# First version of a three-phase cross-attention block: weight preparation, a software-pipelined attention loop over 64 sequence pairs, and a GELU feed-forward loop, all with hand-placed semaphores

A Trainium2 kernel in raw Bass, reviewed for correctness before it was run.

## The reference

~~~python
import numpy as np
import jax
import jax.numpy as jnp
def _softmax(x, axis=-1):
    return jax.nn.softmax(x, axis=axis)
def _gelu(x):
    return jax.nn.gelu(x, approximate=True)
def _silu(x):
    return jax.nn.silu(x)
def _sigmoid(x):
    return jax.nn.sigmoid(x)
def _layernorm(x, axis=-1, eps=1e-05):
    m = jnp.mean(x, axis=axis, keepdims=True)
    v = jnp.var(x, axis=axis, keepdims=True)
    return (x - m) / jnp.sqrt(v + eps)
def _scatter_add(tgt, idx, src, axis=0):
    return tgt.at[idx].add(src)
def _segment_sum(src, seg, n):
    return jax.ops.segment_sum(src, seg, n)
kernel_name = 'mk_xattn_seq_d1_seqx_r8_836d87'
def setup_inputs(seed: int=0):
    np.random.seed(seed)
    _w = jnp.asarray
    def _rec_inputs():
        import jax
        import jax.numpy as jnp
        _rk = jax.random.key(seed)
        x = -0.0002928 + 1 * jax.random.normal(jax.random.fold_in(_rk, 1), (128, 64, 128), jnp.float32)
        _lenS = 64 - jax.random.randint(jax.random.fold_in(_rk, 7), (128,), 0, max(1, 64 // 4) + 1, jnp.int32)
        _lenS2 = 64 - jax.random.randint(jax.random.fold_in(_rk, 8), (128,), 0, max(1, 64 // 4) + 1, jnp.int32)
        _ctx_1024P = jax.random.normal(jax.random.fold_in(_rk, 11), (128, 16, 128), jnp.float32)
        _ctx_1024c = jax.random.dirichlet(jax.random.fold_in(_rk, 511), 0.3 * jnp.ones((16,), jnp.float32), (128, 64))
        _ctx_1024t = jnp.einsum('bsk,bkd->bsd', _ctx_1024c, _ctx_1024P)
        _ctx_1024t = _ctx_1024t * jax.lax.rsqrt(jnp.mean(jnp.square(_ctx_1024t)) + 1e-12) * 0.953939
        ctx_1024 = 4.13588e-05 + 0.999923 * (_ctx_1024t + 0.3 * jax.random.normal(jax.random.fold_in(_rk, 611), (128, 64, 128), jnp.float32))
        return (x, ctx_1024)
    x, ctx_1024 = _rec_inputs()
    def _L0_xattn_setup():
        import jax, jax.numpy as jnp
        import numpy as np
        DIM = 128
        HEADS = 16
        D_HEAD = 64
        INNER = HEADS * D_HEAD
        FF_INNER = 4 * DIM
        def _block(x, context, Wq, Wk, Wv, Wo, bo, W1, b1, W2, b2):
            B, Lq, _ = x.shape
            scale = 1.0 / np.sqrt(D_HEAD).astype(np.float32)
            q = (x @ Wq).reshape(B, Lq, HEADS, D_HEAD)
            k = (context @ Wk).reshape(B, -1, HEADS, D_HEAD)
            v = (context @ Wv).reshape(B, -1, HEADS, D_HEAD)
            sim = jnp.einsum('bqhd,bkhd->bhqk', q, k) * scale
            attn = jax.nn.softmax(sim, axis=-1)
            out = jnp.einsum('bhqk,bkhd->bqhd', attn, v).reshape(B, Lq, INNER)
            x = out @ Wo + bo + x
            h = jax.nn.gelu(x @ W1 + b1, approximate=False)
            return h @ W2 + b2 + x
        key = jax.random.key(seed)
        ks = jax.random.split(key, 12)
        s = lambda fan_in: 1.0 / np.sqrt(fan_in)
        x = jax.random.normal(ks[0], (4, 128, DIM), dtype=jnp.float32)
        context = jax.random.normal(ks[1], (4, 256, DIM), dtype=jnp.float32)
        Wq = jax.random.normal(ks[2], (DIM, INNER), dtype=jnp.float32) * s(DIM)
        Wk = jax.random.normal(ks[3], (DIM, INNER), dtype=jnp.float32) * s(DIM)
        Wv = jax.random.normal(ks[4], (DIM, INNER), dtype=jnp.float32) * s(DIM)
        Wo = jax.random.normal(ks[5], (INNER, DIM), dtype=jnp.float32) * s(INNER)
        bo = jax.random.normal(ks[6], (DIM,), dtype=jnp.float32) * 0.01
        W1 = jax.random.normal(ks[7], (DIM, FF_INNER), dtype=jnp.float32) * s(DIM)
        b1 = jax.random.normal(ks[8], (FF_INNER,), dtype=jnp.float32) * 0.01
        W2 = jax.random.normal(ks[9], (FF_INNER, DIM), dtype=jnp.float32) * s(FF_INNER)
        b2 = jax.random.normal(ks[10], (DIM,), dtype=jnp.float32) * 0.01
        return {'x': x, 'context': context, 'Wq': Wq, 'Wk': Wk, 'Wv': Wv, 'Wo': Wo, 'bo': bo, 'W1': W1, 'b1': b1, 'W2': W2, 'b2': b2}
    _L0_xattn_all = _L0_xattn_setup()
    _L0_xattn_in = {k: v for k, v in _L0_xattn_all.items() if k in ('Wq', 'Wk', 'Wv', 'Wo', 'bo', 'W1', 'b1', 'W2', 'b2')}
    del _L0_xattn_all
    return {'x': x, 'ctx_1024': ctx_1024, 'L0_xattn_Wq': _L0_xattn_in['Wq'], 'L0_xattn_Wk': _L0_xattn_in['Wk'], 'L0_xattn_Wv': _L0_xattn_in['Wv'], 'L0_xattn_Wo': _L0_xattn_in['Wo'], 'L0_xattn_bo': _L0_xattn_in['bo'], 'L0_xattn_W1': _L0_xattn_in['W1'], 'L0_xattn_b1': _L0_xattn_in['b1'], 'L0_xattn_W2': _L0_xattn_in['W2'], 'L0_xattn_b2': _L0_xattn_in['b2']}
def reference(x, ctx_1024, L0_xattn_Wq, L0_xattn_Wk, L0_xattn_Wv, L0_xattn_Wo, L0_xattn_bo, L0_xattn_W1, L0_xattn_b1, L0_xattn_W2, L0_xattn_b2):
    import jax
    import jax.numpy as jnp
    def _L0_xattn_ref(x, context, Wq, Wk, Wv, Wo, bo, W1, b1, W2, b2):
        import jax, jax.numpy as jnp
        import numpy as np
        DIM = 128
        HEADS = 16
        D_HEAD = 64
        INNER = HEADS * D_HEAD
        FF_INNER = 4 * DIM
        def _block(x, context, Wq, Wk, Wv, Wo, bo, W1, b1, W2, b2):
            B, Lq, _ = x.shape
            scale = 1.0 / np.sqrt(D_HEAD).astype(np.float32)
            q = (x @ Wq).reshape(B, Lq, HEADS, D_HEAD)
            k = (context @ Wk).reshape(B, -1, HEADS, D_HEAD)
            v = (context @ Wv).reshape(B, -1, HEADS, D_HEAD)
            sim = jnp.einsum('bqhd,bkhd->bhqk', q, k) * scale
            attn = jax.nn.softmax(sim, axis=-1)
            out = jnp.einsum('bhqk,bkhd->bqhd', attn, v).reshape(B, Lq, INNER)
            x = out @ Wo + bo + x
            h = jax.nn.gelu(x @ W1 + b1, approximate=False)
            return h @ W2 + b2 + x
        return _block(x, context, Wq, Wk, Wv, Wo, bo, W1, b1, W2, b2)
    x = _L0_xattn_ref(x, ctx_1024, L0_xattn_Wq, L0_xattn_Wk, L0_xattn_Wv, L0_xattn_Wo, L0_xattn_bo, L0_xattn_W1, L0_xattn_b1, L0_xattn_W2, L0_xattn_b2)
    return x
_drawn_inputs = setup_inputs
def setup_inputs(seed=0):
    import zlib
    import numpy as np
    out = dict(_drawn_inputs(seed))
    spreads = {}
    factors = {'L0_xattn_bo': 6.166, 'L0_xattn_b1': 8.0, 'L0_xattn_b2': 6.88}
    for name, (base, spread) in spreads.items():
        noise = np.random.default_rng([zlib.crc32(name.encode()), seed]).standard_normal(out[name].shape)
        drawn = base * np.exp(spread * noise) if base else spread * noise
        out[name] = jnp.asarray(drawn.astype(out[name].dtype))
    for name, factor in factors.items():
        out[name] = (out[name] * factor).astype(out[name].dtype)
    return out
~~~

## The kernel

A first version; none has passed the check yet.

The kernel folds Wv and Wo into one matrix per head. It then runs attention over pairs of 64-token sequences, with zero-padded keys so that two heads share one score matmul. Projections and the feed-forward use split hi/lo float32r products for near-fp32 accuracy, while scores and attention stay in fp32. In the attention phase each step scores and projects pair p, finishes pair p-1, and prepares q or k for the next group. Counting semaphores with closed-form targets link the engines, and the first and last rounds are peeled out of the loops.

~~~python
from contextlib import ExitStack
import concourse.bass as bass
from concourse import mybir
FP32 = mybir.dt.float32
FP32R = mybir.dt.float32r
ALU = mybir.AluOpType
ACT = mybir.ActivationFunctionType
AX = mybir.AxisListType
def cross_attention_block(nc, x, context, wq, wk, wv, wo, bo, w1, b1, w2, b2, out):
    sequences, length, dim = x.shape
    inner = wq.shape[1]
    ff = w1.shape[1]
    d_head = 64
    P = 128
    HP = inner // P
    FC = ff // P
    tokens = sequences * length
    PAIRS = tokens // P
    GROUPS = PAIRS // 2
    GT = 2 * P
    HALF = HP // 2
    BANK = 512
    SCALE = float(d_head) ** -0.5
    ROUNDS = PAIRS // 4
    FT = 4 * P
    FSTEPS = tokens // FT
    x_rows = x.rearrange("b l d -> (b l) d").rearrange("(t p) d -> p t d", p=P)
    c_rows = context.rearrange("b l d -> (b l) d").rearrange("(t p) d -> p t d", p=P)
    out_rows = out.rearrange("b l d -> (b l) d").rearrange("(t p) d -> p t d", p=P)
    with ExitStack() as outer:
        def sb(name, shape, dt=FP32, to=outer):
            return to.enter_context(nc.sbuf_tensor(name, shape, dt))
        def sem(name, to=outer):
            return to.enter_context(nc.semaphore(name))
        bank = [outer.enter_context(nc.psum_tensor(f"bank{n}", [P, BANK], FP32)) for n in range(8)]
        ident = sb("ident", [P, P])
        wq_hi, wq_lo = sb("wq_hi", [P, inner], FP32R), sb("wq_lo", [P, inner], FP32R)
        wk_hi, wk_lo = sb("wk_hi", [P, inner], FP32R), sb("wk_lo", [P, inner], FP32R)
        vo_hi, vo_lo = sb("vo_hi", [P, 2, HP, dim], FP32R), sb("vo_lo", [P, 2, HP, dim], FP32R)
        w1_hi, w1_lo = sb("w1_hi", [P, ff], FP32R), sb("w1_lo", [P, ff], FP32R)
        w2_hi, w2_lo = sb("w2_hi", [P, FC, dim], FP32R), sb("w2_lo", [P, FC, dim], FP32R)
        bo_all = sb("bo_all", [P, 2, dim])
        b1_col, b2_col = sb("b1_col", [P, FC]), sb("b2_col", [P, 1])
        x1 = sb("x1", [P, PAIRS, dim])
        with ExitStack() as ctx:
            wq_f, wk_f, wv_f = (sb(n, [P, inner], to=ctx) for n in ("wq_f", "wk_f", "wv_f"))
            wo_f, wvT = sb("wo_f", [P, HP, dim], to=ctx), sb("wvT", [P, HP, dim], to=ctx)
            w1_f, w2_f = sb("w1_f", [P, ff], to=ctx), sb("w2_f", [P, FC, dim], to=ctx)
            loaded = [sem(f"loaded{n}", ctx) for n in range(4)]
            zeroed, ident_ready = sem("zeroed", ctx), sem("ident_ready", ctx)
            turned, wvT_ready, vo_ready = sem("turned", ctx), sem("wvT_ready", ctx), sem("vo_ready", ctx)
            rounded, split = sem("rounded", ctx), sem("split", ctx)
            with nc.Block() as block:
                @block.sync
                def _(sp):
                    sp.dma_start(wv_f[:, :], wv).then_inc(loaded[0], 16)
                    sp.dma_start(wo_f[:, :, :], wo.rearrange("(h p) n -> p h n", p=P)).then_inc(loaded[0], 16)
                    sp.dma_start(wq_f[:, :], wq).then_inc(loaded[1], 16)
                    sp.dma_start(wk_f[:, :], wk).then_inc(loaded[1], 16)
                    sp.dma_start(w1_f[:, :], w1).then_inc(loaded[2], 16)
                    sp.dma_start(w2_f[:, :, :], w2.rearrange("(c p) n -> p c n", p=P)).then_inc(loaded[2], 16)
                    for n in range(2):
                        sp.dma_start(bo_all[:, n, :], bo.partition_broadcast(P)).then_inc(loaded[3], 16)
                    with nc.allow_non_contiguous_dma(reason="512 biases, once"):
                        sp.dma_start(b1_col[:, :], b1.rearrange("(c p) -> p c", p=P)).then_inc(loaded[3], 16)
                        sp.dma_start(b2_col[:, :], b2.rearrange("(p o) -> p o", o=1)).then_inc(loaded[3], 16)
                    sp.wait_ge(loaded[3], 64)
                @block.gpsimd
                def _(pool):
                    nc.gpsimd.memset(ident[:, :], 0.0).then_inc(zeroed, 1)
                    pool.wait_ge(zeroed, 1)
                    nc.gpsimd.affine_select(out=ident[:, :], in_=ident[:, :], compare_op=ALU.not_equal,
                                            fill=1.0, base=0, pattern=[[-1, P]],
                                            channel_multiplier=1).then_inc(ident_ready, 1)
                @block.tensor
                def _(pe):
                    pe.wait_ge(loaded[0], 32)
                    pe.wait_ge(ident_ready, 1)
                    for h in range(HP):
                        last = nc.tensor.transpose(bank[h // 4][:, (h % 4) * P:(h % 4 + 1) * P],
                                                   wv_f[:, h * P:(h + 1) * P], ident[:, :])
                    last.then_inc(turned, 1)
                    pe.wait_ge(wvT_ready, 1)
                    for h in range(HP):
                        for odd in range(2):
                            r = slice(odd * d_head, (odd + 1) * d_head)
                            last = nc.tensor.matmul(bank[2 + 2 * odd + h // 4][:, (h % 4) * P:(h % 4 + 1) * P],
                                                    wvT[r, h, :], wo_f[r, h, :], start=True, stop=True)
                    last.then_inc(vo_ready, 1)
                @block.scalar
                def _(act):
                    act.wait_ge(turned, 1)
                    for n in range(2):
                        last = nc.scalar.activation(wvT[:, 4 * n:4 * n + 4, :], bank[n][:, :].rearrange(
                            "p (h n) -> p h n", h=4), ACT.Copy)
                    last.then_inc(wvT_ready, 1)
                    act.wait_ge(loaded[1], 32)
                    nc.scalar.activation(wq_hi[:, :], wq_f[:, :], ACT.Copy).then_inc(rounded, 1)
                    nc.scalar.activation(wk_hi[:, :], wk_f[:, :], ACT.Copy).then_inc(rounded, 1)
                    act.wait_ge(loaded[2], 32)
                    nc.scalar.activation(w1_hi[:, :], w1_f[:, :], ACT.Copy).then_inc(rounded, 1)
                    nc.scalar.activation(w2_hi[:, :, :], w2_f[:, :, :], ACT.Copy).then_inc(rounded, 1)
                    act.wait_ge(vo_ready, 1)
                    for n in range(4):
                        nc.scalar.activation(vo_hi[:, n // 2, 4 * (n % 2):4 * (n % 2) + 4, :],
                                             bank[2 + n][:, :].rearrange("p (h n) -> p h n", h=4),
                                             ACT.Copy).then_inc(rounded, 1)
                @block.vector
                def _(dve):
                    dve.wait_ge(loaded[1], 32)
                    dve.wait_ge(loaded[2], 32)
                    dve.wait_ge(rounded, 4)
                    nc.vector.tensor_tensor(wq_lo[:, :], wq_f[:, :], wq_hi[:, :].bitcast(FP32), ALU.subtract)
                    nc.vector.tensor_tensor(wk_lo[:, :], wk_f[:, :], wk_hi[:, :].bitcast(FP32), ALU.subtract)
                    nc.vector.tensor_tensor(w1_lo[:, :], w1_f[:, :], w1_hi[:, :].bitcast(FP32), ALU.subtract)
                    nc.vector.tensor_tensor(w2_lo[:, :, :], w2_f[:, :, :], w2_hi[:, :, :].bitcast(FP32),
                                            ALU.subtract)
                    for n in range(4):
                        hs = slice(4 * (n % 2), 4 * (n % 2) + 4)
                        dve.wait_ge(rounded, 5 + n)
                        last = nc.vector.tensor_tensor(
                            vo_lo[:, n // 2, hs, :], bank[2 + n][:, :].rearrange("p (h n) -> p h n", h=4),
                            vo_hi[:, n // 2, hs, :].bitcast(FP32), ALU.subtract)
                    last.then_inc(split, 1)
                    dve.wait_ge(split, 1)
        with ExitStack() as ctx:
            xt_in = [sb(f"x_in{n}", [P, 2, dim], to=ctx) for n in range(2)]
            ct_in = [sb(f"c_in{n}", [P, 2, dim], to=ctx) for n in range(2)]
            xT_hi = [sb(f"xT_hi{n}", [P, GT], FP32R, ctx) for n in range(2)]
            xT_lo = [sb(f"xT_lo{n}", [P, GT], FP32R, ctx) for n in range(2)]
            cT_hi = [sb(f"cT_hi{n}", [P, 2, 3 * length], FP32R, ctx) for n in range(2)]
            cT_lo = [sb(f"cT_lo{n}", [P, 2, 3 * length], FP32R, ctx) for n in range(2)]
            qT = [sb(f"qT{n}", [P, HP, GT], to=ctx) for n in range(2)]
            kT = [sb(f"kT{n}", [P, HP, 2, 4, length], to=ctx) for n in range(2)]
            cvo = [sb(f"cvo{n}", [P, 2, HP, dim], to=ctx) for n in range(2)]
            probs = [sb(f"probs{n}", [P, 2 * HP, length], to=ctx) for n in range(2)]
            probsT = [sb(f"probsT{n}", [P, HP, P], to=ctx) for n in range(2)]
            top = [sb(f"top{n}", [P, 2 * HP], to=ctx) for n in range(2)]
            total = [sb(f"total{n}", [P, 2 * HP], to=ctx) for n in range(2)]
            inverse = [sb(f"inverse{n}", [P, 2 * HP], to=ctx) for n in range(2)]
            score_bank, proj_bank, turn_bank, out_bank = bank[0:2], bank[2:6], bank[6], bank[7]
            arrived = [sem(f"arrived{n}", ctx) for n in range(2)]
            kT_zeroed = sem("kT_zeroed", ctx)
            inputs_turned = sem("inputs_turned", ctx)
            hi_ready = sem("hi_ready", ctx)
            lo_ready = sem("lo_ready", ctx)
            bias_added = sem("bias_added", ctx)
            proj_ready = sem("proj_ready", ctx)
            proj_act = sem("proj_act", ctx)
            proj_dve = sem("proj_dve", ctx)
            scores_ready = sem("scores_ready", ctx)
            top_ready = sem("top_ready", ctx)
            shifted = sem("shifted", ctx)
            exp_ready = sem("exp_ready", ctx)
            total_ready = sem("total_ready", ctx)
            inverse_ready = sem("inverse_ready", ctx)
            probs_ready = sem("probs_ready", ctx)
            probs_turned = sem("probs_turned", ctx)
            probsT_act = sem("probsT_act", ctx)
            probsT_dve = sem("probsT_dve", ctx)
            out_ready = sem("out_ready", ctx)
            out_added = sem("out_added", ctx)
            def proj_made(p, n):
                return 8 * p + 8 + n + 1
            def taken_by_act(p, n):
                return 6 * p + 8 + (n + 1 if n < 2 else n - 1)
            def taken_by_dve(p, n):
                return 2 * p + (n - 1)
            with nc.Block() as block:
                @block.sync
                def _(sp):
                    for g in range(2):
                        sp.dma_start(xt_in[g][:, :, :], x_rows[:, 2 * g:2 * g + 2, :]).then_inc(arrived[g], 16)
                        sp.dma_start(ct_in[g][:, :, :], c_rows[:, 2 * g:2 * g + 2, :]).then_inc(arrived[g], 16)
                    with sp.Fori(1, ROUNDS) as i:
                        for n in range(2):
                            sp.wait_ge(inputs_turned, 2 * i + n - 1)
                            sp.wait_ge(bias_added, 2 * i + n - 1)
                            at = i * 4 + 2 * n
                            sp.dma_start(xt_in[n][:, :, :], x_rows[:, bass.ds(at, 2), :]).then_inc(arrived[n], 16)
                            sp.dma_start(ct_in[n][:, :, :], c_rows[:, bass.ds(at, 2), :]).then_inc(arrived[n], 16)
                @block.gpsimd
                def _(pool):
                    def add_bias(i, n):
                        pool.wait_ge(arrived[n], 32 * i + 32)
                        nc.gpsimd.tensor_tensor(x1[:, bass.ds(i * 4 + 2 * n, 2), :], xt_in[n][:, :, :],
                                                bo_all[:, :, :], ALU.add).then_inc(bias_added, 1)
                    def normalise(i, j):
                        p = 4 * i + j
                        for h in range(2):
                            s = slice(h * HP, (h + 1) * HP)
                            v = probs[j % 2][:, s, :]
                            pool.wait_ge(exp_ready, 2 * p + h + 1)
                            pool.wait_ge(inverse_ready, 2 * p + h + 1)
                            nc.gpsimd.tensor_tensor(
                                v, v, inverse[j % 2][:, s].unsqueeze(2).broadcast_to([P, HP, length]),
                                ALU.mult).then_inc(probs_ready, 1)
                    for n in range(2):
                        nc.gpsimd.memset(kT[n][:, :, :, :, :], 0.0).then_inc(kT_zeroed, 1)
                    for n in range(2):
                        add_bias(0, n)
                    with pool.Fori(0, ROUNDS - 1) as i:
                        for j in range(4):
                            normalise(i, j)
                            if j % 2:
                                add_bias(i + 1, j // 2)
                    for j in range(4):
                        normalise(ROUNDS - 1, j)
                @block.tensor
                def _(pe):
                    def turn_inputs(i, n, p):
                        pe.wait_ge(arrived[n], 32 * i + 32)
                        if not isinstance(p, int) or p >= 0:
                            pe.wait_ge(probsT_dve, p)
                        else:
                            pe.wait_ge(lo_ready, 2 * i + n)
                        for s, t in enumerate((xt_in[n][:, 0, :], xt_in[n][:, 1, :],
                                               ct_in[n][:, 0, :], ct_in[n][:, 1, :])):
                            last = nc.tensor.transpose(turn_bank[:, s * P:(s + 1) * P], t, ident[:, :])
                        last.then_inc(inputs_turned, 1)
                    def make_qk(p, group, n, which, bank_no):
                        hi, lo = (wq_hi, wq_lo) if which == 0 else (wk_hi, wk_lo)
                        if which == 0:
                            in_hi, in_lo = xT_hi[n][:, :], xT_lo[n][:, :]
                        else:
                            in_hi, in_lo = cT_hi[n][:, :, 0:P], cT_lo[n][:, :, 0:P]
                        to = proj_bank[bank_no]
                        for h in range(2):
                            cols = slice((2 * bank_no + h) * P, (2 * bank_no + h + 1) * P)
                            o = to[:, h * GT:(h + 1) * GT]
                            o = o if which == 0 else o.rearrange("p (t n) -> p t n", t=2)
                            nc.tensor.matmul(o, hi[:, cols], in_hi, start=True, stop=False)
                            nc.tensor.matmul(o, hi[:, cols], in_lo, start=False, stop=False)
                            last = nc.tensor.matmul(o, lo[:, cols], in_hi, start=False, stop=True)
                        last.then_inc(proj_ready, 1)
                    def scores(i, j):
                        p, g = 4 * i + j, j // 2
                        for h in range(HP):
                            if h % HALF == 0 and (not isinstance(p, int) or p > 0):
                                pe.wait_ge(shifted, 2 * p - 1 + h // HALF)
                            if j % 2 == 0 and h % 2 == 0:
                                pe.wait_ge(proj_act, taken_by_act(p - 1, 4 + h // 2)
                                           if not isinstance(p, int) or p > 0 else 4 + h // 2 + 1)
                            for b in range(2):
                                at = (j % 2) * P + b * length
                                last = nc.tensor.matmul(
                                    score_bank[h // HALF][b * length:(b + 1) * length,
                                                          (h % HALF) * P:(h % HALF + 1) * P],
                                    qT[g][:, h, at:at + length],
                                    kT[g][:, h, j % 2, 2 * b:2 * b + 2, :].rearrange("p s k -> p (s k)"),
                                    start=True, stop=True)
                            if h % HALF == HALF - 1:
                                last.then_inc(scores_ready, 1)
                    def make_cvo(i, j):
                        p, g = 4 * i + j, j // 2
                        pe.wait_ge(hi_ready, 2 * i + g + 1)
                        pe.wait_ge(lo_ready, 2 * i + g + 1)
                        for n in range(4):
                            odd, hs = n // 2, slice(4 * (n % 2), 4 * (n % 2) + 4)
                            pe.wait_ge(proj_act, taken_by_act(p - 1, 4 + n))
                            rows = slice(odd * length, odd * length + P)
                            c_hi, c_lo = cT_hi[g][:, j % 2, rows], cT_lo[g][:, j % 2, rows]
                            w_hi = vo_hi[:, odd, hs, :].rearrange("p h n -> p (h n)")
                            w_lo = vo_lo[:, odd, hs, :].rearrange("p h n -> p (h n)")
                            nc.tensor.matmul(proj_bank[n][:, :], c_hi, w_hi, start=True, stop=False)
                            nc.tensor.matmul(proj_bank[n][:, :], c_hi, w_lo, start=False, stop=False)
                            nc.tensor.matmul(proj_bank[n][:, :], c_lo, w_hi, start=False,
                                             stop=True).then_inc(proj_ready, 1)
                    def turn_probs(p, buf, h, input_groups):
                        pe.wait_ge(probs_ready, 2 * p + h + 1)
                        if h == 0:
                            pe.wait_ge(lo_ready, input_groups)
                            if not isinstance(p, int) or p > 0:
                                pe.wait_ge(probsT_dve, p)
                        else:
                            pe.wait_ge(probsT_act, p + 1)
                        for n in range(HALF):
                            at = 2 * (h * HALF + n)
                            last = nc.tensor.transpose(
                                turn_bank[:, n * P:(n + 1) * P],
                                probs[buf][:, at:at + 2, :].rearrange("p s k -> p (s k)"), ident[:, :])
                        last.then_inc(probs_turned, 1)
                    def attend(p, buf):
                        pe.wait_ge(probsT_act, p + 1)
                        pe.wait_ge(probsT_dve, p + 1)
                        pe.wait_ge(proj_act, taken_by_act(p, 1))
                        pe.wait_ge(proj_dve, taken_by_dve(p, 3))
                        if not isinstance(p, int) or p > 0:
                            pe.wait_ge(out_added, p)
                        for h in range(HP):
                            for b in range(2):
                                rows = slice(b * length, (b + 1) * length)
                                last = nc.tensor.matmul(out_bank[rows, 0:dim], probsT[buf][:, h, rows],
                                                        cvo[buf][:, b, h, :], start=h == 0, stop=h == HP - 1)
                        last.then_inc(out_ready, 1)
                    def step(i, j, more):
                        p, g = 4 * i + j, j // 2
                        ahead = more or j < 2
                        scores(i, j)
                        make_cvo(i, j)
                        seen = 2 * i + g + 2 if more or j < 2 else 2 * i + 2
                        before = not isinstance(p, int) or p > 0
                        if before:
                            turn_probs(p - 1, (j + 1) % 2, 0, seen)
                        for n in range(2):
                            if ahead:
                                qk_bank(i, j, n)
                        if before:
                            turn_probs(p - 1, (j + 1) % 2, 1, seen)
                        for n in range(2, 4):
                            if ahead:
                                qk_bank(i, j, n)
                        if before:
                            attend(p - 1, (j + 1) % 2)
                        if more and j % 2:
                            turn_inputs(i + 1, g, p)
                    def qk_bank(i, j, n):
                        p, g = 4 * i + j, j // 2
                        pe.wait_ge(hi_ready, 2 * i + g + 2)
                        pe.wait_ge(lo_ready, 2 * i + g + 2)
                        if n < 2:
                            pe.wait_ge(proj_act, taken_by_act(p, n))
                        else:
                            pe.wait_ge(proj_dve, taken_by_dve(p, n))
                        make_qk(p, None, (g + 1) % 2, j % 2, n)
                    turn_inputs(0, 0, -2)
                    for which in range(2):
                        for n in range(4):
                            if which == 0:
                                pe.wait_ge(hi_ready, 1)
                                pe.wait_ge(lo_ready, 1)
                            else:
                                pe.wait_ge(proj_act, n + 1)
                            make_qk(None, None, 0, which, n)
                    turn_inputs(0, 1, -1)
                    pe.wait_ge(kT_zeroed, 2)
                    for j in range(4):
                        step(0, j, True)
                    with pe.Fori(1, ROUNDS - 1) as i:
                        for j in range(4):
                            step(i, j, True)
                    for j in range(4):
                        step(ROUNDS - 1, j, False)
                    turn_probs(PAIRS - 1, 1, 0, GROUPS)
                    turn_probs(PAIRS - 1, 1, 1, GROUPS)
                    attend(PAIRS - 1, 1)
                @block.scalar
                def _(act):
                    def round_inputs(i, n):
                        act.wait_ge(inputs_turned, 2 * i + n + 1)
                        c = turn_bank[:, GT:2 * GT].rearrange("p (t n) -> p t n", t=2)
                        nc.scalar.activation(xT_hi[n][:, :], turn_bank[:, 0:GT], ACT.Copy)
                        nc.scalar.activation(cT_hi[n][:, :, 0:P], c, ACT.Copy)
                        nc.scalar.activation(cT_hi[n][:, :, P:P + length], c[:, :, 0:length],
                                             ACT.Copy).then_inc(hi_ready, 1)
                    def take_q(n, bank_no, made):
                        act.wait_ge(proj_ready, made)
                        nc.scalar.activation(qT[n][:, 2 * bank_no:2 * bank_no + 2, :],
                                             proj_bank[bank_no][:, :].rearrange("p (h t) -> p h t", h=2),
                                             ACT.Copy).then_inc(proj_act, 1)
                    def take_k(n, bank_no, made):
                        act.wait_ge(proj_ready, made)
                        k = kT[n][:, 2 * bank_no:2 * bank_no + 2, :, :, :].rearrange("p h t s k -> p (h t) s k")
                        src = proj_bank[bank_no][:, :].rearrange("p (m s k) -> p m s k", s=2, k=length)
                        nc.scalar.activation(k[0:d_head, :, 0:4:3, :], src[0:d_head], ACT.Copy)
                        nc.scalar.activation(k[d_head:P, :, 1:3, :], src[d_head:P],
                                             ACT.Copy).then_inc(proj_act, 1)
                    def exponentials(i, j, h):
                        p = 4 * i + j
                        v = probs[j % 2][:, h * HP:(h + 1) * HP, :]
                        act.wait_ge(shifted, 2 * p + h + 1)
                        nc.scalar.activation(v, v, ACT.Exp, scale=SCALE).then_inc(exp_ready, 1)
                    def take_cvo(i, j, n):
                        p = 4 * i + j
                        act.wait_ge(proj_ready, proj_made(p, n))
                        src = proj_bank[n][:, :].rearrange("p (h n) -> p h n", h=4)
                        nc.scalar.activation(cvo[j % 2][0:length, 0, 4 * n:4 * n + 4, :], src[0:length], ACT.Copy)
                        nc.scalar.activation(cvo[j % 2][length:P, 1, 4 * n:4 * n + 4, :], src[length:P],
                                             ACT.Copy).then_inc(proj_act, 1)
                    def take_probsT(p, buf):
                        act.wait_ge(probs_turned, 2 * p + 1)
                        nc.scalar.activation(probsT[buf][:, 0:HALF, :],
                                             turn_bank[:, :].rearrange("p (h n) -> p h n", h=HALF),
                                             ACT.Copy).then_inc(probsT_act, 1)
                    def step(i, j, more):
                        p, g = 4 * i + j, j // 2
                        for h in range(2):
                            exponentials(i, j, h)
                            take_cvo(i, j, h)
                        if not isinstance(p, int) or p > 0:
                            take_probsT(p - 1, (j + 1) % 2)
                        if more or j < 2:
                            for n in range(4):
                                (take_k if j % 2 else take_q)((g + 1) % 2, n, proj_made(p, 4 + n))
                        if more and j % 2:
                            round_inputs(i + 1, g)
                    round_inputs(0, 0)
                    for n in range(4):
                        take_q(0, n, n + 1)
                    act.wait_ge(kT_zeroed, 2)
                    for n in range(4):
                        take_k(0, n, 4 + n + 1)
                    round_inputs(0, 1)
                    for j in range(4):
                        step(0, j, True)
                    with act.Fori(1, ROUNDS - 1) as i:
                        for j in range(4):
                            step(i, j, True)
                    for j in range(4):
                        step(ROUNDS - 1, j, False)
                    take_probsT(PAIRS - 1, 1)
                @block.vector
                def _(dve):
                    def split_inputs(i, n):
                        dve.wait_ge(hi_ready, 2 * i + n + 1)
                        c = turn_bank[:, GT:2 * GT].rearrange("p (t n) -> p t n", t=2)
                        nc.vector.tensor_tensor(xT_lo[n][:, :], turn_bank[:, 0:GT],
                                                xT_hi[n][:, :].bitcast(FP32), ALU.subtract)
                        nc.vector.tensor_tensor(cT_lo[n][:, :, 0:P], c,
                                                cT_hi[n][:, :, 0:P].bitcast(FP32), ALU.subtract)
                        nc.vector.tensor_tensor(cT_lo[n][:, :, P:P + length], c[:, :, 0:length],
                                                cT_hi[n][:, :, 0:length].bitcast(FP32),
                                                ALU.subtract).then_inc(lo_ready, 1)
                    def shift(i, j, h):
                        p = 4 * i + j
                        s = slice(h * HP, (h + 1) * HP)
                        v = score_bank[h][:, :].rearrange("p (s k) -> p s k", k=length)
                        dve.wait_ge(scores_ready, 2 * p + h + 1)
                        nc.vector.reduce_max(top[j % 2][:, s], v, AX.X).then_inc(top_ready, 1)
                        if not isinstance(p, int) or p > 1:
                            dve.wait_ge(probs_turned, 2 * p + h - 3)
                        dve.wait_ge(top_ready, 2 * p + h + 1)
                        nc.vector.tensor_tensor(probs[j % 2][:, s, :], v,
                                                top[j % 2][:, s].unsqueeze(2).broadcast_to([P, HP, length]),
                                                ALU.subtract).then_inc(shifted, 1)
                    def take_cvo(i, j, n):
                        p = 4 * i + j
                        dve.wait_ge(proj_ready, proj_made(p, n))
                        src = proj_bank[n][:, :].rearrange("p (h n) -> p h n", h=4)
                        hs = slice(4 * (n - 2), 4 * (n - 2) + 4)
                        nc.vector.tensor_copy(cvo[j % 2][0:length, 1, hs, :], src[0:length])
                        nc.vector.tensor_copy(cvo[j % 2][length:P, 0, hs, :],
                                              src[length:P]).then_inc(proj_dve, 1)
                    def invert_sums(i, j, h):
                        p = 4 * i + j
                        s = slice(h * HP, (h + 1) * HP)
                        dve.wait_ge(exp_ready, 2 * p + h + 1)
                        nc.vector.reduce_sum(total[j % 2][:, s], probs[j % 2][:, s, :], AX.X).then_inc(total_ready, 1)
                        dve.wait_ge(total_ready, 2 * p + h + 1)
                        nc.vector.reciprocal(inverse[j % 2][:, s], total[j % 2][:, s]).then_inc(inverse_ready, 1)
                    def take_probsT(p, buf):
                        dve.wait_ge(probs_turned, 2 * p + 2)
                        nc.vector.tensor_copy(probsT[buf][:, HALF:HP, :],
                                              turn_bank[:, :].rearrange("p (h n) -> p h n", h=HALF)
                                              ).then_inc(probsT_dve, 1)
                    def add_output(p, groups):
                        dve.wait_ge(bias_added, groups)
                        dve.wait_ge(out_ready, p + 1)
                        at = x1[:, bass.ds(p, 1), :].rearrange("p o n -> p (o n)")
                        nc.vector.tensor_tensor(at, out_bank[:, 0:dim], at, ALU.add).then_inc(out_added, 1)
                    def step(i, j, more):
                        p, g = 4 * i + j, j // 2
                        shift(i, j, 0)
                        shift(i, j, 1)
                        take_cvo(i, j, 2)
                        take_cvo(i, j, 3)
                        invert_sums(i, j, 0)
                        invert_sums(i, j, 1)
                        if not isinstance(p, int) or p > 0:
                            take_probsT(p - 1, (j + 1) % 2)
                            add_output(p - 1, 2 * i + g + 1)
                        if more and j % 2:
                            split_inputs(i + 1, g)
                    split_inputs(0, 0)
                    split_inputs(0, 1)
                    for j in range(4):
                        step(0, j, True)
                    with dve.Fori(1, ROUNDS - 1) as i:
                        for j in range(4):
                            step(i, j, True)
                    for j in range(4):
                        step(ROUNDS - 1, j, False)
                    take_probsT(PAIRS - 1, 1)
                    add_output(PAIRS - 1, GROUPS)
        with ExitStack() as ctx:
            x1_in = [sb(f"x1_in{n}", [P, 4, dim], to=ctx) for n in range(2)]
            x1T_hi = [sb(f"x1T_hi{n}", [P, FT], FP32R, ctx) for n in range(2)]
            x1T_lo = [sb(f"x1T_lo{n}", [P, FT], FP32R, ctx) for n in range(2)]
            hidden = [sb(f"hidden{n}", [P, FC, FT], to=ctx) for n in range(2)]
            hidden_hi = [sb(f"hidden_hi{n}", [P, FC, FT], FP32R, ctx) for n in range(2)]
            hidden_lo = [sb(f"hidden_lo{n}", [P, FC, FT], FP32R, ctx) for n in range(2)]
            yT = [sb(f"yT{n}", [P, FT], to=ctx) for n in range(2)]
            y = [sb(f"y{n}", [P, 4, dim], to=ctx) for n in range(2)]
            up_bank, in_bank, down_bank, back_bank = bank[0:4], bank[4], bank[5], bank[6]
            copied = sem("copied", ctx)
            x1_turned = sem("x1_turned", ctx)
            x1_hi_ready = sem("x1_hi_ready", ctx)
            x1_lo_ready = sem("x1_lo_ready", ctx)
            up_ready = sem("up_ready", ctx)
            hidden_ready = sem("hidden_ready", ctx)
            hidden_hi_ready = sem("hidden_hi_ready", ctx)
            hidden_lo_ready = sem("hidden_lo_ready", ctx)
            down_ready = sem("down_ready", ctx)
            yT_ready = sem("yT_ready", ctx)
            y_turned = sem("y_turned", ctx)
            y_ready = sem("y_ready", ctx)
            stored = [sem(f"stored{n}", ctx) for n in range(2)]
            with nc.Block() as block:
                @block.gpsimd
                def _(pool):
                    def copy_x1(t, n, before):
                        if before:
                            pool.wait_ge(x1_turned, t - 1)
                        nc.gpsimd.tensor_copy(x1_in[n][:, :, :], x1[:, bass.ds(t * 4, 4), :]).then_inc(copied, 1)
                    copy_x1(0, 0, False)
                    copy_x1(1, 1, False)
                    with pool.Fori(1, FSTEPS // 2) as i:
                        for n in range(2):
                            copy_x1(2 * i + n, n, True)
                @block.tensor
                def _(pe):
                    def turn_x1(t, n, before):
                        pe.wait_ge(copied, t + 1)
                        if before:
                            pe.wait_ge(x1_lo_ready, t)
                        for s in range(4):
                            last = nc.tensor.transpose(in_bank[:, s * P:(s + 1) * P], x1_in[n][:, s, :], ident[:, :])
                        last.then_inc(x1_turned, 1)
                    def up(t, n, before):
                        pe.wait_ge(x1_hi_ready, t + 1)
                        pe.wait_ge(x1_lo_ready, t + 1)
                        for c in range(FC):
                            if before:
                                pe.wait_ge(hidden_ready, FC * t - FC + c + 1)
                            cols = slice(c * P, (c + 1) * P)
                            nc.tensor.matmul(up_bank[c][:, :], w1_hi[:, cols], x1T_hi[n][:, :], start=True, stop=False)
                            nc.tensor.matmul(up_bank[c][:, :], w1_hi[:, cols], x1T_lo[n][:, :], start=False, stop=False)
                            nc.tensor.matmul(up_bank[c][:, :], w1_lo[:, cols], x1T_hi[n][:, :], start=False,
                                             stop=True).then_inc(up_ready, 1)
                    def down(t, n, before):
                        if before:
                            pe.wait_ge(yT_ready, t)
                        for c in range(FC):
                            pe.wait_ge(hidden_hi_ready, FC * t + c + 1)
                            nc.tensor.matmul(down_bank[:, :], w2_hi[:, c, :], hidden_hi[n][:, c, :], start=c == 0, stop=False)
                            nc.tensor.matmul(down_bank[:, :], w2_lo[:, c, :], hidden_hi[n][:, c, :], start=False, stop=False)
                            pe.wait_ge(hidden_lo_ready, FC * t + c + 1)
                            last = nc.tensor.matmul(down_bank[:, :], w2_hi[:, c, :], hidden_lo[n][:, c, :],
                                                    start=False, stop=c == FC - 1)
                        last.then_inc(down_ready, 1)
                    def turn_y(t, n, before):
                        pe.wait_ge(yT_ready, t + 1)
                        if before:
                            pe.wait_ge(y_ready, t)
                        for s in range(4):
                            last = nc.tensor.transpose(back_bank[:, s * P:(s + 1) * P], yT[n][:, s * P:(s + 1) * P],
                                                       ident[:, :])
                        last.then_inc(y_turned, 1)
                    turn_x1(0, 0, False)
                    up(0, 0, False)
                    turn_x1(1, 1, True)
                    up(1, 1, True)
                    turn_x1(2, 0, True)
                    down(0, 0, False)
                    up(2, 0, True)
                    turn_x1(3, 1, True)
                    down(1, 1, True)
                    turn_y(0, 0, False)
                    up(3, 1, True)
                    turn_x1(4, 0, True)
                    down(2, 0, True)
                    turn_y(1, 1, True)
                    with pe.Fori(2, FSTEPS // 2 - 1) as i:
                        for n in range(2):
                            up(2 * i + n, n, True)
                            turn_x1(2 * i + n + 1, 1 - n, True)
                            down(2 * i + n - 1, 1 - n, True)
                            turn_y(2 * i + n - 2, n, True)
                    t = FSTEPS - 2
                    up(t, 0, True)
                    turn_x1(t + 1, 1, True)
                    down(t - 1, 1, True)
                    turn_y(t - 2, 0, True)
                    up(t + 1, 1, True)
                    down(t, 0, True)
                    turn_y(t - 1, 1, True)
                    down(t + 1, 1, True)
                    turn_y(t, 0, True)
                    turn_y(t + 1, 1, True)
                @block.scalar
                def _(act):
                    def round_x1(t, n):
                        act.wait_ge(x1_turned, t + 1)
                        nc.scalar.activation(x1T_hi[n][:, :], in_bank[:, :], ACT.Copy).then_inc(x1_hi_ready, 1)
                    def gelu(t, n):
                        for c in range(FC):
                            act.wait_ge(up_ready, FC * t + c + 1)
                            nc.scalar.activation(hidden[n][:, c, :], up_bank[c][:, :], ACT.Gelu,
                                                 bias=b1_col[:, c:c + 1]).then_inc(hidden_ready, 1)
                    def add_b2(t, n):
                        act.wait_ge(down_ready, t + 1)
                        nc.scalar.activation(yT[n][:, :], down_bank[:, :], ACT.Identity,
                                             bias=b2_col[:, 0:1]).then_inc(yT_ready, 1)
                    def step(t, n, before):
                        if before:
                            act.wait_ge(hidden_lo_ready, FC * t - FC)
                        gelu(t, n)
                        round_x1(t + 1, 1 - n)
                        if before:
                            add_b2(t - 1, 1 - n)
                    round_x1(0, 0)
                    step(0, 0, False)
                    gelu(1, 1)
                    round_x1(2, 0)
                    add_b2(0, 0)
                    with act.Fori(1, FSTEPS // 2 - 1) as i:
                        for n in range(2):
                            step(2 * i + n, n, True)
                    t = FSTEPS - 2
                    step(t, 0, True)
                    act.wait_ge(hidden_lo_ready, FC * t)
                    gelu(t + 1, 1)
                    add_b2(t, 0)
                    add_b2(t + 1, 1)
                @block.vector
                def _(dve):
                    def split_x1(t, n):
                        dve.wait_ge(x1_hi_ready, t + 1)
                        nc.vector.tensor_tensor(x1T_lo[n][:, :], in_bank[:, :], x1T_hi[n][:, :].bitcast(FP32),
                                                ALU.subtract).then_inc(x1_lo_ready, 1)
                    def split_hidden(t, n):
                        for c in range(FC):
                            dve.wait_ge(hidden_ready, FC * t + c + 1)
                            nc.vector.tensor_copy(hidden_hi[n][:, c, :], hidden[n][:, c, :]).then_inc(hidden_hi_ready, 1)
                            dve.wait_ge(hidden_hi_ready, FC * t + c + 1)
                            nc.vector.tensor_tensor(hidden_lo[n][:, c, :], hidden[n][:, c, :],
                                                    hidden_hi[n][:, c, :].bitcast(FP32),
                                                    ALU.subtract).then_inc(hidden_lo_ready, 1)
                    def add_x1(t, n, writes):
                        dve.wait_ge(y_turned, t + 1)
                        if writes is not None:
                            dve.wait_ge(stored[n], writes)
                        nc.vector.tensor_tensor(y[n][:, :, :], back_bank[:, :].rearrange("p (t n) -> p t n", t=4),
                                                x1[:, bass.ds(t * 4, 4), :], ALU.add).then_inc(y_ready, 1)
                    split_x1(0, 0)
                    split_hidden(0, 0)
                    split_x1(1, 1)
                    split_hidden(1, 1)
                    split_x1(2, 0)
                    split_hidden(2, 0)
                    split_x1(3, 1)
                    add_x1(0, 0, None)
                    split_hidden(3, 1)
                    split_x1(4, 0)
                    add_x1(1, 1, None)
                    with dve.Fori(2, FSTEPS // 2 - 1) as i:
                        for n in range(2):
                            split_hidden(2 * i + n, n)
                            split_x1(2 * i + n + 1, 1 - n)
                            add_x1(2 * i + n - 2, n, 16 * i - 16)
                    t = FSTEPS - 2
                    split_hidden(t, 0)
                    split_x1(t + 1, 1)
                    add_x1(t - 2, 0, 16 * (t // 2) - 16)
                    split_hidden(t + 1, 1)
                    add_x1(t - 1, 1, 16 * (t // 2) - 16)
                    add_x1(t, 0, 16 * (t // 2))
                    add_x1(t + 1, 1, 16 * (t // 2))
                @block.sync
                def _(sp):
                    with sp.Fori(0, FSTEPS // 2) as i:
                        for n in range(2):
                            sp.wait_ge(y_ready, 2 * i + n + 1)
                            sp.dma_start(out_rows[:, bass.ds(i * 8 + 4 * n, 4), :],
                                         y[n][:, :, :]).then_inc(stored[n], 16)
                    for n in range(2):
                        sp.wait_ge(stored[n], 16 * (FSTEPS // 2))
_INS = ["x", "ctx_1024", "L0_xattn_Wq", "L0_xattn_Wk", "L0_xattn_Wv", "L0_xattn_Wo", "L0_xattn_bo",
        "L0_xattn_W1", "L0_xattn_b1", "L0_xattn_W2", "L0_xattn_b2"]
def kernel(**inputs):
    import numpy as _np
    import concourse.bacc as _bacc
    from concourse import mybir as _mybir
    from concourse.bass_utils import run_bass_kernel_spmd as _run
    nc = _bacc.Bacc("TRN2", target_bir_lowering=False, num_devices=1)
    arrays, args = {}, []
    for name in _INS:
        a = _np.ascontiguousarray(inputs[name])
        arrays[f"in_{name}_dram"] = a
        args.append(nc.dram_tensor(f"in_{name}_dram", a.shape, _mybir.dt.from_np(a.dtype), kind="ExternalInput").ap())
    out = nc.dram_tensor("out_dram", inputs["x"].shape, _mybir.dt.float32, kind="ExternalOutput").ap()
    cross_attention_block(nc, *args, out)
    return _run(nc, [arrays], core_ids=[0]).results[0]["out_dram"]
~~~

## The check

The check is the build for the chip, then a run in the instruction-level simulator with its race detector on. The run must end, and the outputs must be finite and agree with the reference within bounds. The ways it can end:

A. it passes
B. a data race: two accesses to the same memory (SBUF, PSUM or DRAM) that nothing orders, a PSUM bank conflict among them
C. a semaphore race: a wait that different increments can meet, or an increment or clear that is not ordered with a wait and can change what the wait sees
D. deadlock or hang: instructions wait on each other for ever, whether the build finds the cycle, the simulator stops, or the run times out
E. NaN or inf turns up in an output or on the way
F. wrong values: finite, but they differ from the reference by more than the check allows
G. a read of memory that was never written or still holds another tile's data, or an access out of bounds
H. the build refuses the kernel: no space, an operand or instruction that the hardware rules do not allow, or a check of the builder such as low-precision accumulation
I. the chip stops the program with an error

## The review, before the run

Sizes: HP=8, FC=4, PAIRS=64, GROUPS=32, ROUNDS=16, FSTEPS=16. SBUF per partition is about 74 KB persistent plus at most 94 KB per phase, so it fits.

**Weight phase.** Each `loaded[n]` wait equals the sum of its DMAs (32, 32, 32, 64). Even and odd row tiles write different banks through `bank[2 + 2 * odd + h // 4]`. DVE follows ACT one bank behind through `rounded`. Safe. The one assumption is that semaphores start the next phase at zero, which the code does not show.

**Layouts.** Key slots 0,3 (even head) and 1,2 (odd head) give [even, odd] for b=0 and [odd, even] for b=1. The rotated `cT` rows give `cvo` the same order. `kT` is zeroed before use by `kT_zeroed`. Safe.

**turn_bank.** It is shared by input and probability transposes. `seen` equals the number of groups turned so far (2 at p=0, 32 in the last round). `probsT_act` and `probsT_dve` separate the two halves. Safe.

**score_bank, probs, inverse.** `shifted >= 2p-1+h//HALF` frees a score bank. `probs_turned >= 2p+h-3` frees `probs` of pair p-2, and `inverse` follows transitively. Safe.

**cvo, qT, kT, xT, cT.** Each overwrite waits on a PE increment issued after the last PE read of that buffer. Safe.

**out_bank.** The two interleaved accumulation groups use rows 0-63 and 64-127. The Trainium skill's page "PSUM — Partial Sum Buffer" gives zero regions per bank and quadrant, so one `start` does not disturb the other group. `out_added >= p` guards reuse.

**Inputs.** `arrived[n]` gains 32 per load. A reload waits for both `inputs_turned` and `bias_added`. Safe.

**proj_bank counters: the least trusted place.** The targets are closed forms:
- `proj_made(p, n)` = 8p+8+n+1 assumes eight `proj_ready` increments in every earlier step.
- `taken_by_act(p, n)` = 6p+8+... assumes six `proj_act` increments in every earlier step.

At the front they hold: the prologue gives 8 and 8, and `taken_by_act(-1, 4+n)` = 5+n is exactly the k take of bank n.

They fail in the peeled last round. PE has `ahead = more or j < 2`, and ACT has `if more or j < 2:` around the q/k takes. With `more=False`, step j=2 (p=62) makes and takes no q/k. It adds only four to `proj_ready` and two to `proj_act`. Step p=63 still uses the full strides.

- `proj_act` after step 62 is 8 + 62·6 + 2 = 382. In `make_cvo(15, 3)`, PE executes `pe.wait_ge(proj_act, taken_by_act(p - 1, 4 + n))`. For p-1=62, n=0 the target is 372+8+3 = 383.
- The next `proj_act` increment can only come from ACT's `take_cvo(15, 3, 0)`. That waits on `proj_made(63, 0)` = 504+8+1 = 513. `proj_ready` stands at 8 + 62·8 + 4 = 508, and the next increment needs PE to pass its own wait.
- Even without the PE wait, step 63 would reach only 512, so ACT's 513 can never be met. DVE's `take_cvo(15, 3, 2)` wants 515.

PE and ACT therefore wait on each other at pair 63, DVE follows, Pool waits for `inverse_ready`, and the block never ends. At p=62 the wait uses `taken_by_act(61, 4+n)`, and step 61 (j=1) did make k, so the stall is exactly at the last pair. `taken_by_dve` is unaffected, because DVE takes two banks in every step.

**Feed-forward.** It is not reached. Buffer parity and the waits that were sampled look consistent.

**Earlier failure?** No unordered access or bank overlap was found in the steps before 63. Operand shapes, dtypes and partition starts look legal.

Chances: A 2%, B 3%, C 2%, D 87%, E 1%, F 1%, G 1%, H 3%, I 0%.
Forecast: D.

## The result

The version deadlocked.

~~~text
DeadlockException: Deadlock detected!
simulate(): machine quiescent with 46 timeline(s) still parked — deadlock:
  core 0 I-1673: parked on DeviceAcquire { device: Engine { engine: PE, component: WAIT_STAGE }, role: OTHER, parts: DeviceParts { mask: 65535, mode: 0 } }
  core 0 I-1673: parked on SemWait { wait: SyncWait { sync_type: semaphore, id: 119, ant_name: Some("proj_act"), wait_mode: sem_ge_imm, wait_value: Some(383), wait_reg: None }, receive_overhead_ns: 29 }
  core 0 I-1674: parked on DeviceAcquire { device: Engine { engine: PE, component: WAIT_STAGE }, role: OTHER, parts: DeviceParts { mask: 65535, mode: 0 } }
  core 0 I-1675: parked on DeviceAcquire { device: Engine { engine: PE, component: WAIT_STAGE }, role: OTHER, parts: DeviceParts { mask: 65535, mode: 0 } }
  core 0 I-1677: parked on DeviceAcquire { device: Engine { engine: PE, component: WAIT_STAGE }, role: OTHER, parts: DeviceParts { mask: 65535, mode: 0 } }
  core 0 I-1678: parked on DeviceAcquire { device: Engine { engine: PE, component: WAIT_STAGE }, role: OTHER, parts: DeviceParts { mask: 65535, mode: 0 } }
  core 0 I-1679: parked on DeviceAcquire { device: Engine { engine: PE, component: WAIT_STAGE }, role: OTHER, parts: DeviceParts { mask: 65535, mode: 0 } }
  core 0 I-1681: parked on DeviceAcquire { device: Engine { engine: PE, component: WAIT_STAGE }, role: OTHER, parts: DeviceParts { mask: 65535, mode: 0 } }
  core 0 I-1682: parked on DeviceAcquire { device: Engine { engine: PE, component: WAIT_STAGE }, role: OTHER, parts: DeviceParts { mask: 65535, mode: 0 } }
  core 0 I-2145: parked on SemWait { wait: SyncWait { sync_type: semaphore, id: 118, ant_name: Some("proj_ready"), wait_mode: sem_ge_imm, wait_value: Some(513), wait_reg: None }, receive_overhead_ns: 8 }
  core 0 I-2146: parked on DeviceAcquire { device: Engine { engine: Activation, component: WAIT_STAGE }, role: OTHER, parts: DeviceParts { mask: 65535, mode: 0 } }
  core 0 I-2148: parked on DeviceAcquire { device: Engine { engine: Activation, component: WAIT_STAGE }, role: OTHER, parts: DeviceParts { mask: 65535, mode: 0 } }
  core 0 I-2150: parked on DeviceAcquire { device: Engine { engine: Activation, component: WAIT_STAGE }, role: OTHER, parts:
~~~

## The repair

A later version passed the same check. Against the failing version:

~~~diff
--- before.py
+++ after.py
@@ -160,10 +160,12 @@
             probsT_dve = sem("probsT_dve", ctx)
             out_ready = sem("out_ready", ctx)
             out_added = sem("out_added", ctx)
+            def without_qk(p):
+                return 4 if isinstance(p, int) and p == PAIRS - 1 else 0
             def proj_made(p, n):
-                return 8 * p + 8 + n + 1
+                return 8 * p + 8 + n + 1 - without_qk(p)
             def taken_by_act(p, n):
-                return 6 * p + 8 + (n + 1 if n < 2 else n - 1)
+                return 6 * p + 8 + (n + 1 if n < 2 else n - 1) - without_qk(p)
             def taken_by_dve(p, n):
                 return 2 * p + (n - 1)
             with nc.Block() as block:
@@ -257,7 +259,12 @@
                         pe.wait_ge(lo_ready, 2 * i + g + 1)
                         for n in range(4):
                             odd, hs = n // 2, slice(4 * (n % 2), 4 * (n % 2) + 4)
-                            pe.wait_ge(proj_act, taken_by_act(p - 1, 4 + n))
+                            if not without_qk(p):
+                                pe.wait_ge(proj_act, taken_by_act(p - 1, 4 + n))
+                            elif n < 2:
+                                pe.wait_ge(proj_act, taken_by_act(p - 1, n))
+                            else:
+                                pe.wait_ge(proj_dve, taken_by_dve(p - 1, n))
                             rows = slice(odd * length, odd * length + P)
                             c_hi, c_lo = cT_hi[g][:, j % 2, rows], cT_lo[g][:, j % 2, rows]
                             w_hi = vo_hi[:, odd, hs, :].rearrange("p h n -> p (h n)")
~~~

## Which parts matter

Each of these was run through the same check:

- only the part of the repair at lines 163 to 166 (from `def proj_made(p, n):`) of the failing version: deadlocked, as before

## Why

Two closed forms assume that every step of the attention phase adds the same number of increments. `proj_made(p, n)`, returning `8 * p + 8 + n + 1`, allows eight `proj_ready` increments per earlier step. `taken_by_act(p, n)`, with `6 * p + 8`, allows six `proj_act` increments. In a full step these are four cvo banks plus four q or k banks made by PE, and two cvo takes plus four q or k takes by ACT.

The peeled last round, `step(ROUNDS - 1, j, False)`, breaks this. PE has `ahead = more or j < 2` and ACT has `if more or j < 2:`, so steps j=2 (p=62) and j=3 (p=63) make and take no q or k. Those guards are right, since no later group exists. The formulas ignore them.

The counts are:
- After step 61, `proj_ready` is 8 + 62·8 = 504 and `proj_act` is 8 + 62·6 = 380. Every wait executed in the steps up to p=62 is met.
- Step 62 adds four and two, giving 508 and 382.

In step 63, PE runs `scores(15, 3)` and then enters `make_cvo(15, 3)`. For n=0 it stops at `pe.wait_ge(proj_act, taken_by_act(p - 1, 4 + n))`, whose target is 372 + 8 + 3 = 383. This is the shown wait on `proj_act` with value 383. It names a q take of step 62 (j=2) that does not exist.

ACT's last `proj_act` increment came from `take_cvo(15, 2, 1)`. Its next would come from `take_cvo(15, 3, 0)`, which first waits for `proj_made(63, 0)` = 504 + 8 + 1 = 513, the other value in the message. PE's next `proj_ready` increment is on the matmul placed after its own wait. So PE waits on ACT's later take, ACT waits on PE's later matmul, and neither moves. The `WAIT_STAGE` lines name the PE and Activation wait stages rather than a semaphore.

The repair has two hunks. The first adds `without_qk` and subtracts 4 at p=63 in both formulas. ACT and DVE then wait for 509 to 512, which PE's four cvo banks supply. The final `attend` waits for `taken_by_act(63, 1)` = 384, which is 382 plus two cvo takes; the old target was 388.

That hunk alone was run and deadlocked as before. `without_qk(62)` is 0, so PE still asks for 383 while the count is 382, and ACT's 509 stays out of reach at 508.

The second hunk changes PE's wait at p=63. For banks 0 and 1 it uses `taken_by_act(p - 1, n)`, which is 381 and 382. For banks 2 and 3 it uses `taken_by_dve(p - 1, n)`, which is 125 and 126; DVE has made 2·63 = 126 takes after step 62.

This cures the fault and does not merely silence the check. Each wait names the last real reader of the bank: ACT's cvo take for banks 0 and 1, DVE's for banks 2 and 3.

By the arithmetic the second hunk alone, with `without_qk` defined but not subtracted in the formulas (not run), would still hang. PE would pass, `proj_ready` would stop at 512, and ACT would wait for 513. Both hunks are therefore needed. The branch for `not without_qk(p)` keeps the old wait for every other pair.

The printed tool text is cut off, so the places where DVE and Pool stopped are not shown. By code order DVE would stop at 515 in `take_cvo(15, 3, 2)`, and Pool at `inverse_ready`.

## On a chip

It would do harm: the targets 383 and 513 exceed any count the program can produce, so PE and ACT would wait for ever and the run would end in a timeout. This rests on the counts in the code and on the Trainium skill's page "Debugging Trainium Hangs", which lists unsatisfiable semaphore waits as a cause of hangs; no chip run is shown.

## The review in hindsight

The review was right in letter, place and numbers. The deciding step was to test the closed forms against the peeled round: "With `more=False`, step j=2 (p=62) makes and takes no q/k. It adds only four to `proj_ready` and two to `proj_act`."

It then set actual counts against targets, 382 against 383 and 508 against 513. Both targets appear in the tool's message.

It also checked that p=62 still passes, because step 61 made k, and so fixed the stall at the last pair. Its remark that ACT's 513 could not be met "Even without the PE wait" pointed to two separate wrong targets. That agrees with the partial run, in which correcting the formulas alone still deadlocked.

It did not mention the final `attend(PAIRS - 1, 1)`, whose target of 388 would also have been out of reach; that does not affect the forecast. No real flaw shows in the reasoning.

## What to carry to other kernels

Where semaphore targets are closed forms in the step number, count the increments of every peeled first and last step and compare them with the stride. A step that skips optional work lowers every later target that counts past that work, on the semaphores which that work would have incremented. Correct the totals and also the waits that name the skipped work: here corrected totals alone still deadlocked, because one wait still pointed at a take that never happens. The replacement waits should cover every engine that really read the buffer since it was last written.
